# Reworked semaphore baselines and start-of-trip waits across SP, Pool, PE, ACT and DVE in the two-layer attention kernel

A Trainium2 kernel in raw Bass, reviewed for correctness before it was run.

## The reference

~~~python
import numpy as np
import jax
import jax.numpy as jnp
def _softmax(x, axis=-1):
    return jax.nn.softmax(x, axis=axis)
def _gelu(x):
    return jax.nn.gelu(x, approximate=True)
def _silu(x):
    return jax.nn.silu(x)
def _sigmoid(x):
    return jax.nn.sigmoid(x)
def _layernorm(x, axis=-1, eps=1e-5):
    m = jnp.mean(x, axis=axis, keepdims=True)
    v = jnp.var(x, axis=axis, keepdims=True)
    return (x - m) / jnp.sqrt(v + eps)
def _scatter_add(tgt, idx, src, axis=0):
    return tgt.at[idx].add(src)
def _segment_sum(src, seg, n):
    return jax.ops.segment_sum(src, seg, n)
kernel_name = 'mk_conv_preact_d2_conv_nchw256_cc35da'
def setup_inputs(seed: int = 0):
    np.random.seed(seed)
    _w = jnp.asarray
    def _rec_inputs():
        import jax
        import jax.numpy as jnp
        _gk = jax.random.key(seed)
        x = 7.22e-05 + 1 * jax.random.normal(jax.random.fold_in(_gk, 1), (8, 256, 64, 64), jnp.float32)
        return x
    x = _rec_inputs()
    def _L0_conv_setup():
        import jax, jax.numpy as jnp
        import numpy as np
        from jax import lax
        DIM = 8
        HEADS = 32
        SCALE = 5
        EPS = 1e-15
        def _conv2d(x, w, groups=1, pad=0):
            return lax.conv_general_dilated(x, w, window_strides=(1, 1), padding=[(pad, pad), (pad, pad)], dimension_numbers=('NCHW', 'OIHW', 'NCHW'), feature_group_count=groups)
        key = jax.random.key(seed)
        ks = jax.random.split(key, 5)
        B, C, H, W = (8, 256, 64, 64)
        td = HEADS * DIM
        x = jax.random.normal(ks[0], (B, C, H, W), jnp.float32)
        w_qkv = jax.random.normal(ks[1], (3 * td, C, 1, 1), jnp.float32) * 0.05
        w_dw = jax.random.normal(ks[2], (3 * td, 1, SCALE, SCALE), jnp.float32) * 0.05
        w_pw = jax.random.normal(ks[3], (3 * td, 3 * td // (3 * HEADS), 1, 1), jnp.float32) * 0.1
        w_proj = jax.random.normal(ks[4], (C, td * 2, 1, 1), jnp.float32) * 0.05
        return {'x': x, 'w_qkv': w_qkv, 'w_dw': w_dw, 'w_pw': w_pw, 'w_proj': w_proj}
    _L0_conv_all = _L0_conv_setup()
    _L0_conv_in = {k: v for k, v in _L0_conv_all.items() if k in ('w_qkv', 'w_dw', 'w_pw', 'w_proj', )}
    del _L0_conv_all
    def _L1_conv_setup():
        import jax, jax.numpy as jnp
        import numpy as np
        B, C, H, W = (8, 256, 64, 64)
        NH, D = (4, 64)
        BLKQ = BLKK = 64
        TOPK_RATIO = 0.1
        EPS = 1e-06
        def _sla_forward(x, qkv_w, out_w, proj_lw, proj_lb):
            Bn, Cn, Hn, Wn = x.shape
            L = Hn * Wn
            nQ, nK = (L // BLKQ, L // BLKK)
            T = max(1, int(TOPK_RATIO * nK))
            xf = x.reshape(Bn, Cn, L)
            qkv = jnp.einsum('oc,bcl->bol', qkv_w, xf)
            q, k, v = jnp.split(qkv, 3, axis=1)
            def to_bhld(t):
                return t.reshape(Bn, NH, D, L).transpose(0, 1, 3, 2)
            q, k, v = (to_bhld(q), to_bhld(k), to_bhld(v))
            qr = q.reshape(Bn, NH, nQ, BLKQ, D)
            kr = k.reshape(Bn, NH, nK, BLKK, D)
            vr = v.reshape(Bn, NH, nK, BLKK, D)
            qb = qr.mean(axis=3)
            kb = kr.mean(axis=3)
            blk_scores = jnp.einsum('bhnd,bhmd->bhnm', qb, kb)
            _, lut = jax.lax.top_k(blk_scores, T)
            idx = lut[..., None, None]
            kg = jnp.take_along_axis(kr[:, :, None], idx, axis=3)
            vg = jnp.take_along_axis(vr[:, :, None], idx, axis=3)
            kg = kg.reshape(Bn, NH, nQ, T * BLKK, D)
            vg = vg.reshape(Bn, NH, nQ, T * BLKK, D)
            scale = D ** (-0.5)
            s = jnp.einsum('bhnqd,bhnkd->bhnqk', qr, kg) * scale
            p = jax.nn.softmax(s, axis=-1)
            o_s = jnp.einsum('bhnqk,bhnkd->bhnqd', p, vg)
            c_q = jax.nn.softmax(q, axis=-1)
            c_k = jax.nn.softmax(k, axis=-1)
            c_kr = c_k.reshape(Bn, NH, nK, BLKK, D)
            kvb = jnp.einsum('bhmkd,bhmke->bhmde', c_kr, vr)
            ksum = c_kr.sum(axis=3)
            sel = jax.nn.one_hot(lut, nK, dtype=q.dtype).sum(axis=3)
            comp = 1.0 - sel
            kv_q = jnp.einsum('bhnm,bhmde->bhnde', comp, kvb)
            ks_q = jnp.einsum('bhnm,bhmd->bhnd', comp, ksum)
            c_qr = c_q.reshape(Bn, NH, nQ, BLKQ, D)
            num = jnp.einsum('bhnqd,bhnde->bhnqe', c_qr, kv_q)
            den = jnp.einsum('bhnqd,bhnd->bhnq', c_qr, ks_q)
            o_l = num / (den[..., None] + EPS)
            o_l = jnp.einsum('bhnqd,ed->bhnqe', o_l, proj_lw) + proj_lb
            o = (o_s + o_l).reshape(Bn, NH, L, D)
            o = o.transpose(0, 1, 3, 2).reshape(Bn, Cn, L)
            o = jnp.einsum('oc,bcl->bol', out_w, o)
            return o.reshape(Bn, Cn, Hn, Wn)
        key = jax.random.key(seed)
        k1, k2, k3, k4, k5 = jax.random.split(key, 5)
        x = jax.random.normal(k1, (B, C, H, W), dtype=jnp.float32)
        qkv_w = jax.random.normal(k2, (3 * C, C), dtype=jnp.float32) / np.sqrt(C)
        out_w = jax.random.normal(k3, (C, C), dtype=jnp.float32) / np.sqrt(C)
        proj_lw = jax.random.normal(k4, (D, D), dtype=jnp.float32) * 0.02
        proj_lb = jax.random.normal(k5, (D,), dtype=jnp.float32) * 0.02
        return {'x': x, 'qkv_w': qkv_w, 'out_w': out_w, 'proj_lw': proj_lw, 'proj_lb': proj_lb}
    _L1_conv_all = _L1_conv_setup()
    _L1_conv_in = {k: v for k, v in _L1_conv_all.items() if k in ('qkv_w', 'out_w', 'proj_lw', 'proj_lb', )}
    del _L1_conv_all
    return {
        "x": x,
        "L0_conv_w_qkv": _L0_conv_in["w_qkv"],
        "L0_conv_w_dw": _L0_conv_in["w_dw"],
        "L0_conv_w_pw": _L0_conv_in["w_pw"],
        "L0_conv_w_proj": _L0_conv_in["w_proj"],
        "L1_conv_qkv_w": _L1_conv_in["qkv_w"],
        "L1_conv_out_w": _L1_conv_in["out_w"],
        "L1_conv_proj_lw": _L1_conv_in["proj_lw"],
        "L1_conv_proj_lb": _L1_conv_in["proj_lb"],
    }
def reference(x, L0_conv_w_qkv, L0_conv_w_dw, L0_conv_w_pw, L0_conv_w_proj, L1_conv_qkv_w, L1_conv_out_w, L1_conv_proj_lw, L1_conv_proj_lb):
    import jax
    import jax.numpy as jnp
    def _L0_conv_ref(x, w_qkv, w_dw, w_pw, w_proj):
        import jax, jax.numpy as jnp
        import numpy as np
        from jax import lax
        DIM = 8
        HEADS = 32
        SCALE = 5
        EPS = 1e-15
        def _conv2d(x, w, groups=1, pad=0):
            return lax.conv_general_dilated(x, w, window_strides=(1, 1), padding=[(pad, pad), (pad, pad)], dimension_numbers=('NCHW', 'OIHW', 'NCHW'), feature_group_count=groups)
        B, C, H, W = x.shape
        td = HEADS * DIM
        qkv = _conv2d(x, w_qkv)
        agg = _conv2d(qkv, w_dw, groups=3 * td, pad=SCALE // 2)
        agg = _conv2d(agg, w_pw, groups=3 * HEADS)
        ms = jnp.concatenate([qkv, agg], axis=1)
        ms = ms.reshape(B, -1, 3 * DIM, H * W).transpose(0, 1, 3, 2)
        q, k, v = jnp.split(ms, 3, axis=-1)
        q = jax.nn.relu(q)
        k = jax.nn.relu(k)
        v = jnp.pad(v, ((0, 0), (0, 0), (0, 0), (0, 1)), constant_values=1.0)
        kv = jnp.einsum('bgnd,bgne->bgde', k, v)
        out = jnp.einsum('bgnd,bgde->bgne', q, kv)
        out = out[..., :-1] / (out[..., -1:] + EPS)
        out = out.transpose(0, 1, 3, 2).reshape(B, -1, H, W)
        return _conv2d(out, w_proj)
    def _L1_conv_ref(x, qkv_w, out_w, proj_lw, proj_lb):
        import jax, jax.numpy as jnp
        import numpy as np
        B, C, H, W = (8, 256, 64, 64)
        NH, D = (4, 64)
        BLKQ = BLKK = 64
        TOPK_RATIO = 0.1
        EPS = 1e-06
        def _sla_forward(x, qkv_w, out_w, proj_lw, proj_lb):
            Bn, Cn, Hn, Wn = x.shape
            L = Hn * Wn
            nQ, nK = (L // BLKQ, L // BLKK)
            T = max(1, int(TOPK_RATIO * nK))
            xf = x.reshape(Bn, Cn, L)
            qkv = jnp.einsum('oc,bcl->bol', qkv_w, xf)
            q, k, v = jnp.split(qkv, 3, axis=1)
            def to_bhld(t):
                return t.reshape(Bn, NH, D, L).transpose(0, 1, 3, 2)
            q, k, v = (to_bhld(q), to_bhld(k), to_bhld(v))
            qr = q.reshape(Bn, NH, nQ, BLKQ, D)
            kr = k.reshape(Bn, NH, nK, BLKK, D)
            vr = v.reshape(Bn, NH, nK, BLKK, D)
            qb = qr.mean(axis=3)
            kb = kr.mean(axis=3)
            blk_scores = jnp.einsum('bhnd,bhmd->bhnm', qb, kb)
            _, lut = jax.lax.top_k(blk_scores, T)
            idx = lut[..., None, None]
            kg = jnp.take_along_axis(kr[:, :, None], idx, axis=3)
            vg = jnp.take_along_axis(vr[:, :, None], idx, axis=3)
            kg = kg.reshape(Bn, NH, nQ, T * BLKK, D)
            vg = vg.reshape(Bn, NH, nQ, T * BLKK, D)
            scale = D ** (-0.5)
            s = jnp.einsum('bhnqd,bhnkd->bhnqk', qr, kg) * scale
            p = jax.nn.softmax(s, axis=-1)
            o_s = jnp.einsum('bhnqk,bhnkd->bhnqd', p, vg)
            c_q = jax.nn.softmax(q, axis=-1)
            c_k = jax.nn.softmax(k, axis=-1)
            c_kr = c_k.reshape(Bn, NH, nK, BLKK, D)
            kvb = jnp.einsum('bhmkd,bhmke->bhmde', c_kr, vr)
            ksum = c_kr.sum(axis=3)
            sel = jax.nn.one_hot(lut, nK, dtype=q.dtype).sum(axis=3)
            comp = 1.0 - sel
            kv_q = jnp.einsum('bhnm,bhmde->bhnde', comp, kvb)
            ks_q = jnp.einsum('bhnm,bhmd->bhnd', comp, ksum)
            c_qr = c_q.reshape(Bn, NH, nQ, BLKQ, D)
            num = jnp.einsum('bhnqd,bhnde->bhnqe', c_qr, kv_q)
            den = jnp.einsum('bhnqd,bhnd->bhnq', c_qr, ks_q)
            o_l = num / (den[..., None] + EPS)
            o_l = jnp.einsum('bhnqd,ed->bhnqe', o_l, proj_lw) + proj_lb
            o = (o_s + o_l).reshape(Bn, NH, L, D)
            o = o.transpose(0, 1, 3, 2).reshape(Bn, Cn, L)
            o = jnp.einsum('oc,bcl->bol', out_w, o)
            return o.reshape(Bn, Cn, Hn, Wn)
        return _sla_forward(x, qkv_w, out_w, proj_lw, proj_lb)
    def _gn(v, G=32, eps=1e-5):
        B_, C_, H_, W_ = v.shape
        g = v.reshape(B_, G, C_ // G, H_, W_)
        m = jnp.mean(g, axis=(2, 3, 4), keepdims=True)
        s = jnp.var(g, axis=(2, 3, 4), keepdims=True)
        return ((g - m) / jnp.sqrt(s + eps)).reshape(v.shape)
    def _ln_c(v, eps=1e-6):
        m = jnp.mean(v, axis=1, keepdims=True)
        s = jnp.var(v, axis=1, keepdims=True)
        return (v - m) / jnp.sqrt(s + eps)
    def _ln_t(v, eps=1e-5):
        m = jnp.mean(v, axis=-1, keepdims=True)
        s = jnp.var(v, axis=-1, keepdims=True)
        return (v - m) / jnp.sqrt(s + eps)
    def _to_tokens(v):
        B_, C_, H_, W_ = v.shape
        return v.reshape(B_, C_, H_ * W_).transpose(0, 2, 1)
    def _from_tokens(t, like):
        B_, C_, H_, W_ = like.shape
        return t.transpose(0, 2, 1).reshape(B_, C_, H_, W_)
    x = x + _L0_conv_ref(_gn(x), L0_conv_w_qkv, L0_conv_w_dw, L0_conv_w_pw, L0_conv_w_proj)
    x = x + _L1_conv_ref(_gn(x), L1_conv_qkv_w, L1_conv_out_w, L1_conv_proj_lw, L1_conv_proj_lb)
    return x
_drawn_inputs = setup_inputs
def setup_inputs(seed=0):
    import zlib
    import numpy as np
    out = dict(_drawn_inputs(seed))
    spreads = {}
    factors = {'L0_conv_w_dw': 7.886,
     'L0_conv_w_pw': 7.139,
     'L1_conv_proj_lw': 8.0,
     'L1_conv_proj_lb': 3.099}
    for name, (base, spread) in spreads.items():
        noise = np.random.default_rng([zlib.crc32(name.encode()), seed]).standard_normal(out[name].shape)
        drawn = base * np.exp(spread * noise) if base else spread * noise
        out[name] = jnp.asarray(drawn.astype(out[name].dtype))
    for name, factor in factors.items():
        out[name] = (out[name] * factor).astype(out[name].dtype)
    return out
~~~

## The kernel before

This version passed the check below.

Parts that the change does not touch are left out, as marked.

~~~python
from contextlib import ExitStack
import concourse.bass as bass
from concourse import mybir
F32 = mybir.dt.float32
I32 = mybir.dt.int32
U32 = mybir.dt.uint32
ALU = mybir.AluOpType
ACT = mybir.ActivationFunctionType
AX = mybir.AxisListType
P = 128
C, HH, WW = 256, 64, 64
L = HH * WW
KT = C // P
PL, R = 16, 16
PW = R + 1
PAD = PW * PW
CH = 512
NCH = L // CH
NH, D = 4, 64
NBLK = L // D
TOPK = 6
D1 = D + 1
KVW = D + 2 * D1
GN_EPS, ATT_EPS, LIN_EPS = 1e-5, 1e-15, 1e-6
I_QKV, I_CK, I_CV, I_SUM0, I_CQ, I_SUM1, I_ATT0, I_ATT1, I_PROJ, HALF_ITEMS = 0, 24, 32, 40, 58, 66, 82, 98, 114, 130
L0_ITEMS = 2 * HALF_ITEMS
D_ITEMS = KT * NCH
ITEMS = L0_ITEMS + 2 * D_ITEMS
IT = ITEMS // 2
SUM_ITEMS = (18, 16)
PAIRS = 48
PARTS = (1, 2, 0)
TAPS = 72
TP = 16
XADDS = 32
# ... lines 36 to 40 left out
class Order:
    def __init__(self, eng, sem, base, total):
        self.eng, self.sem, self.base, self.total, self.n = eng, sem, base, total, 0
    def after(self, ins):
        self.n += 1
        ins.then_inc(self.sem, 1)
        self.eng.wait_ge(self.sem, self.base + self.n)
    def close(self):
        assert self.n == self.total, (self.n, self.total)
def build(nc, x, w0, taps, wp, w1, wo, lw, lb, consts, out, n_batch):
    with ExitStack() as ctx:
        def sb(name, shape, dt=F32):
            return ctx.enter_context(nc.sbuf_tensor(name, shape, dt))
        def sem(name):
            return ctx.enter_context(nc.semaphore(name))
        W0 = sb("W0", [P, KT, 3 * C])
        WP = sb("WP", [P, 4, C])
        W1 = sb("W1", [P, KT, NH, 3 * D])
        WO = sb("WO", [P, NH, C])
        CST = sb("CST", [P, 2 * P + 4])
        ident, same8 = CST[:, 0:P], CST[:, P:2 * P]
        HALVES = CST[:, 2 * P:2 * P + 2]
        QSC = CST[:, 2 * P + 3:2 * P + 4]
        EPSV = CST[:, 2 * P + 2:2 * P + 3]
        SMALL = 192
        SM = sb("SM", [P, SMALL])
        X = sb("X", [P, KT, L])
        XN = sb("XN", [P, KT, L])
        ARENA = 31098
        arena = sb("arena", [P, ARENA])
        PS = ctx.enter_context(nc.psum_tensor("PS", [P, 8, CH], F32))
# ... lines 72 to 79 left out
        STATS = small.take(KT * 8 * 6).rearrange("p (k c s) -> p k c s", k=KT, c=8)
        MV = small.take(2 * KT)
        GM = small.take(2 * KT)
        DEV = small.take(KT)
        SQ = small.take(KT)
        VAR = small.take(KT)
        STD = small.take(KT)
        RSTD = small.take(KT)
        NBIAS = small.take(KT)
        KSUM = small.take(2)
        BIAS = small.take(KT)
        LB = small.take(1)
        MX = small.take(8)
        SU = small.take(8)
        RC = small.take(8)
        NM = small.take(2)
        DNQ = small.take(4)
        RNQ = small.take(4)
        MX8 = small.take(8 * NH)
        l0 = Region(arena, ARENA)
        RAW = [l0.take(PL * PAD) for _ in range(3)]
        AGG = [RAW[1][:, 0:L], l0.take(L), l0.take(L)]
        IN = [l0.take(2 * PAD) for _ in range(3)]
        OUTG = [l0.take(2 * 256) for _ in range(3)]
        TW = [l0.take(2 * CH) for _ in range(2)]
        DW = [l0.take(8 * TAPS) for _ in range(2)]
        KTS = [l0.take(2 * P) for _ in range(2)]
        VTS = [l0.take(2 * (P + 1)) for _ in range(2)]
        WN, WD = [l0.take(P) for _ in range(2)], [l0.take(P) for _ in range(2)]
        DN = [l0.take(CH) for _ in range(2)]
        ADD0 = DN
        l1 = Region(arena, ARENA)
        KVB = l1.take(NBLK * KVW)
        kvb = KVB.rearrange("p (m n) -> p m n", m=NBLK)
        QS = l1.take(L)
        OT = l1.take(2 * L)
        VN = [l1.take(8 * D1) for _ in range(2)]
        QBD = [l1.take(4 * P) for _ in range(2)]
        PR = [l1.take(TOPK * D) for _ in range(2)]
        PT = [l1.take(TOPK * D) for _ in range(2)]
        SG = [l1.take(8 * D) for _ in range(2)]
        ON = [l1.take(4 * D) for _ in range(2)]
        KVT = l1.take(D1)
        ADD1 = SG
        XBM = PR[0][:, 0:KT * NBLK].rearrange("p (k n) -> p k n", k=KT)
        QB, KB, SC = PT[0][:, 0:4 * NBLK], PT[1][:, 0:4 * NBLK], PR[1][:, 0:4 * NBLK]
        IDX = sb("IDX", [D, 8 * NH], I32)
        IU = sb("IU", [D, 8 * NH], U32)
        IDXR = l1.take(2 * 8 * NBLK)[0:1, :].bitcast(I32)
# ... lines 129 to 146 left out
        s_bias = sem("bias_summed")
        s_ld = sem("x_loaded")
        s_st = sem("x_stored")
        s_mv = sem("channel_stats")
        s_gm = sem("group_sums")
# ... lines 152 to 155 left out
        s_xnd = sem("xn_by_dve")
        s_it = [sem("item_for_act"), sem("item_for_dve")]
        s_free = [sem("bank_freed_by_act"), sem("bank_freed_by_dve")]
        s_zero = sem("zeros_set")
        s_taps = [sem(f"taps_loaded{i}") for i in range(2)]
        s_tw = sem("toeplitz_built")
        s_in = [sem(f"conv_in{i}") for i in range(3)]
        s_og = [sem(f"conv_out{i}") for i in range(3)]
        s_kv = sem("kv_summed")
        s_w2 = sem("kv_weights")
        s_qr = sem("q_relu")
        s_xp = sem("x_added_by_pool")
        s_xbm = sem("block_sums")
        s_qkb = sem("block_qk")
# ... lines 170 to 187 left out
        s_p = sem("scores_exp")
        s_a = sem("linear_scores")
        s_t = sem("probs_turned")
        s_pt = sem("probs_stored")
        s_o = sem("attended")
        s_on = sem("normalised")
        s_ont = sem("outputs_turned")
        s_one = sem("outputs_stored")
        s_settled = sem("settled")
        s_dve = sem("dve_order")
        s_dveb = sem("dve_order_tokens")
        s_dvec = sem("dve_order_attention")
        block = ctx.enter_context(nc.Block())
        def wait_emptied(eng, b, i):
            for e in range(2):
                eng.wait_ge(s_free[e], b * IT + 2 + count(i, e))
        def wait_filled(eng, b, i):
            eng.wait_ge(s_it[i % 2], b * IT + count(i, i % 2))
        def settle(eng):
            eng.sem_inc(s_settled, 1)
        @block.sync
        def _(sp):
            for dst, src in ((W0[:], w0), (WP[:], wp), (W1[:], w1), (WO[0:D], wo), (CST[:], consts),
                             (arena[0:D, 0:P], lw), (LB[0:D, :], lb)):
                sp.dma_start(dst, src).then_inc(s_w, 16)
            with sp.Fori(0, n_batch) as b:
                sp.wait_ge(s_st, b * 32)
                for kt in range(KT):
                    sp.dma_start(X[:, kt, :], x[bass.ds(b, 1), kt].rearrange("o p n -> (o p) n")).then_inc(s_ld, 16)
                def load_taps(t):
                    if t >= 2:
                        sp.wait_ge(s_tw, b * PAIRS + 4 * (t - 1))
                    g, j, hf = t // 6, PARTS[t % 6 // 2], t % 2
                    sp.dma_start(DW[t % 2], taps[j * 2 + g, hf]).then_inc(s_taps[t % 2], 16)
                def load_pair(n):
                    g, j, pr = n // 24, PARTS[n % 24 // 8], n % 8
                    if n % 4 == 0 and 1 <= n // 4 <= 10:
                        load_taps(n // 4 + 1)
                    if n >= 3:
                        wait_filled(sp, b, conv_item(n - 3))
                    if pr == 0:
                        settle(sp)
                        wait_emptied(sp, b, g * HALF_ITEMS + I_QKV + 8 * j + 7)
                    for a in range(2):
                        ch = 8 * (2 * pr + a)
                        sp.dma_start(IN[n % 3][:, a * PAD:(a + 1) * PAD],
                                     RAW[j][ch:ch + 8, :].rearrange("p (f n) -> p f n", f=PL)
                                     ).then_inc(s_in[n % 3], 16)
                def store_pair(n):
                    j, pr = PARTS[n % 24 // 8], n % 8
                    i = conv_item(n)
                    sp.wait_ge(s_free[i % 2], b * IT + 2 + count(i, i % 2))
                    for a in range(2):
                        ch = 8 * (2 * pr + a)
                        sp.dma_start(AGG[j][ch:ch + 8, :].rearrange("p (f n) -> p f n", f=PL),
                                     OUTG[n % 3][:, a * 256:(a + 1) * 256]).then_inc(s_og[n % 3], 16)
                load_taps(0)
                load_taps(1)
                for g in range(2):
                    for k in range(24 + 2):
                        if k < 24:
                            load_pair(24 * g + k)
                        if k >= 2:
                            store_pair(24 * g + k - 2)
                sp.wait_ge(s_idx, b + 1)
                sp.wait_ge(s_zero1, b + 1)
                for hp in range(2):
                    if hp == 1:
                        sp.wait_ge(s_one, b * 64 + 32)
                    for hl in range(2):
                        h = 2 * hp + hl
                        sp.dma_start(IDXR[:, hl * 8 * NBLK:(hl + 1) * 8 * NBLK].rearrange("o (n k) -> o n k", k=8),
                                     IDX[:, 8 * h:8 * h + 8]).then_inc(s_ir[hl], 16)
                    with sp.Fori(0, 2) as hl:
                        hd = b * NH + 2 * hp + hl
                        for gr in range(4):
                            sp.wait_ge(s_raw, hd * TP + 4 * (gr + 1))
                            v = VN[gr % 2].rearrange("p (t n) -> p t n", t=8)[:, :, 0:D]
                            blocks = kvb.rearrange("p (t u) n -> p t u n", u=2)[:, 8 * gr:8 * gr + 8]
                            for u in range(2):
                                for half in range(2):
                                    col = D + D1 * half
                                    sp.dma_start(blocks[D * half:D * (half + 1), :, u, col:col + D],
                                                 v[D * u:D * (u + 1)]).then_inc(s_vd[gr % 2], 16)
                sp.wait_ge(s_xp, (b + 1) * XADDS)
                settle(sp)
                sp.wait_ge(s_free[1], b * IT + 2 + count(ITEMS - 1, 1))
                for kt in range(KT):
                    sp.dma_start(out[bass.ds(b, 1), kt].rearrange("o p n -> (o p) n"), X[:, kt, :]).then_inc(s_st, 16)
            sp.wait_ge(s_st, 32 * n_batch)
        @block.gpsimd
        def _(pool):
            pool.wait_ge(s_bias, 2)
            with pool.Fori(0, n_batch) as b:
                pool.wait_ge(s_it[1], b * IT)
                pool.wait_ge(s_xp, b * XADDS)
                settle(pool)
                for j in range(3):
                    pool.memset(RAW[j], 0.0).then_inc(s_zero, 1)
                for s in range(2):
                    pool.memset(VTS[s].rearrange("p (u n) -> p u n", u=2)[:, :, P:P + 1], 1.0).then_inc(s_zero, 1)
                def toeplitz(n):
                    t = n // 4
                    if n % 4 == 0:
                        pool.wait_ge(s_taps[t % 2], b * 96 + 16 * (t // 2 + 1))
                    if n >= 2:
                        wait_filled(pool, b, conv_item(n - 2))
                    dw = DW[t % 2].rearrange("p (h n) -> p h n", h=8)
                    for a in range(2):
                        hh = 2 * (n % 4) + a
                        o = TW[n % 2][:, a * CH:(a + 1) * CH].rearrange("p (k c q) -> p k c q", k=4, c=8)
                        tap = dw[:, hh, 0:64].rearrange("p (k q) -> p k q", k=4)
                        tap = tap.unsqueeze(2).broadcast_to([P, 4, 8, 16])
                        mix = dw[:, hh, 64:72].unsqueeze(1).unsqueeze(3).broadcast_to([P, 4, 8, 16])
                        last = pool.tensor_tensor(o, tap, mix, ALU.mult)
                    last.then_inc(s_tw, 1)
                def add_to_x(n, i, buf, target):
                    pool.wait_ge(s_free[0], b * IT + 2 + count(i, 0))
                    pool.tensor_tensor(target, target, buf, ALU.add).then_inc(s_xp, 1)
                for g in range(2):
                    for n in range(24 * g, 24 * g + 24):
# ... lines 309 to 331 left out
                for hp in range(2):
                    with pool.Fori(0, 2) as hl:
# ... lines 334 to 342 left out
                        settle(pool)
                        def spread_q(quad, s):
                            src = QS[:, bass.ds(quad * 4 * D, 4 * D)].rearrange("p (n c) -> p n c", n=4)
                            pool.tensor_tensor(QBD[s].rearrange("p (n h c) -> p n h c", n=4, h=2),
                                               src.unsqueeze(2).broadcast_to([P, 4, 2, D]),
# ... lines 348 to 361 left out
        def _(pe):
# ... lines 363 to 373 left out
            with pe.Fori(0, n_batch) as b:
                def bank(i):
                    return PS[:, i % 4, :]
                def claim(i):
                    pe.wait_ge(s_free[i % 2], b * IT + i // 2 + 1)
                def hand(i, ins):
                    ins.then_inc(s_it[i % 2], 1)
                def group_sums(layer):
                    for k in range(2):
# ... lines 383 to 388 left out
                for g in range(2):
# ... lines 390 to 405 left out
                    def kv_sums(src, half, i0):
                        n_items = SUM_ITEMS[src]
                        def add_up(t):
                            i = i0 + t
                            pe.wait_ge(s_free[i % 2], b * IT + 2 + count(i, i % 2))
                            for u in range(2):
                                last = nc.tensor.matmul(PS[:, 4 + src, 0:P + 1], lhsT=KTS[t % 2][:, u * P:(u + 1) * P],
                                                        rhs=VTS[t % 2][:, u * (P + 1):(u + 1) * (P + 1)],
                                                        start=(t == 0 and u == 0), stop=(t == n_items - 1 and u == 1))
                            if t == n_items - 1:
                                last.then_inc(s_kv, 1)
                        for t in range(n_items):
                            claim(i0 + t)
                            for u in range(2):
                                nc.tensor.transpose(bank(i0 + t)[:, u * P:(u + 1) * P], half(1, 2 * t + u), ident)
                                last = nc.tensor.transpose(bank(i0 + t)[:, (2 + u) * P:(3 + u) * P],
                                                           half(2, 2 * t + u), ident)
                            hand(i0 + t, last)
                            if t >= 1:
                                add_up(t - 1)
                        add_up(n_items - 1)
                    def attend(src, i0):
                        pe.wait_ge(s_w2, b * 4 + 2 * g + src + 1)
                        for c in range(NCH):
                            q = chunk_of(RAW[0], c) if src == 0 else AGG[0][:, c * CH:(c + 1) * CH]
                            for i, w in ((i0 + 2 * c, WD[src]), (i0 + 2 * c + 1, WN[src])):
                                claim(i)
                                hand(i, nc.tensor.matmul(bank(i), lhsT=w, rhs=q, start=True, stop=True))
                    def wait_stored(n):
                        for k in range(3):
                            pe.wait_ge(s_og[k], b * 512 + 32 * ((n - k) // 3 + 1))
                    for j in range(3):
                        for c in range(NCH):
                            i = base + I_QKV + 8 * j + c
                            claim(i)
                            for kt in range(KT):
                                last = nc.tensor.matmul(bank(i), lhsT=W0[:, kt, (2 * j + g) * P:(2 * j + g + 1) * P],
                                                        rhs=XN[:, kt, c * CH:(c + 1) * CH],
                                                        start=(kt == 0), stop=(kt == KT - 1))
                            hand(i, last)
                    conv(base + I_CK, 24 * g)
                    conv(base + I_CV, 24 * g + 8)
                    wait_emptied(pe, b, base + I_QKV + 23)
                    kv_sums(0, raw_half, base + I_SUM0)
                    conv(base + I_CQ, 24 * g + 16)
                    wait_stored(24 * g + 15)
                    kv_sums(1, agg_half, base + I_SUM1)
                    pe.wait_ge(s_qr, b * 2 + g + 1)
                    attend(0, base + I_ATT0)
                    wait_stored(24 * g + 23)
                    attend(1, base + I_ATT1)
                    wait_emptied(pe, b, base + I_PROJ - 1)
                    for ot in range(KT):
                        for c in range(NCH):
                            i = base + I_PROJ + NCH * ot + c
                            claim(i)
# ... lines 462 to 484 left out
                for hp in range(2):
                    wait_emptied(pe, b, L0_ITEMS + D_ITEMS * hp - 1)
                    settle(pe)
                    with pe.Fori(0, 2) as hl:
                        hd = b * NH + 2 * hp + hl
                        def turn(p):
# ... lines 491 to 500 left out
                            for u in range(2):
                                t = 2 * (p % 4) + u
                                last = nc.tensor.matmul(PS[:, 7, 0:D1], lhsT=sg[:, (4 * u + 2) * D:(4 * u + 4) * D],
                                                        rhs=vn[:, t * D1:(t + 1) * D1],
                                                        start=(p == 0 and u == 0), stop=(p == TP - 1 and u == 1))
                            last.then_inc(s_tb, 1)
                        for p in range(TP):
# ... lines 508 to 526 left out
                        def offsets(n):
                            regs = [pe.value_load(IDXR[:, bass.ds(hl * (8 * NBLK) + n * 8 + j, 1)], min_val=0,
                                                  max_val=(NBLK - 1) * KVW) for j in range(TOPK)]
                            return regs
                        def turn_probs(m, u8):
                            pe.wait_ge(s_p, hd * NBLK + m + 1)
                            pe.wait_ge(s_a, hd * NBLK + m + 1)
                            for j in range(3):
                                last = nc.tensor.transpose(PS[:, 2 + u8 % 2, j * P:(j + 1) * P],
                                                           PR[u8 % 2][:, j * P:(j + 1) * P], ident)
                            last.then_inc(s_t, 1)
                        def apply(m, u8):
                            off = offsets(m)
                            pe.wait_ge(s_pt, hd * NBLK + m + 1)
                            o = PS[:, 4 + u8 // 4, (u8 % 4) * D1:(u8 % 4 + 1) * D1]
                            nc.tensor.matmul(o, lhsT=QBD[u8 // 4][:, (u8 % 4) * P:(u8 % 4 + 1) * P], rhs=KVT,
                                             start=True, stop=False)
                            for j in range(TOPK):
                                last = nc.tensor.matmul(o, lhsT=PT[u8 % 2][:, (j // 2) * P:(j // 2 + 1) * P],
                                                        rhs=KVB[:, bass.ds(off[j] + (D + D1 * (j % 2)), D1)],
                                                        start=False, stop=(j == TOPK - 1))
                            if u8 % 4 == 3:
                                last.then_inc(s_o, 1)
                        def turn_out(quad, s):
                            pe.wait_ge(s_on, hd * 16 + quad + 1)
                            pe.wait_ge(s_one, hd * 16 + quad)
                            for k in range(2):
                                last = nc.tensor.transpose(PS[:, 6, (2 * s + k) * P:(2 * s + k + 1) * P],
                                                           ON[s][:, k * P:(k + 1) * P], ident)
                            last.then_inc(s_ont, 1)
                        def step(n, u8, first, quad):
                            if u8 % 4 == 0:
                                pe.wait_ge(s_qbd, hd * 16 + quad + 1)
                            off = offsets(n)
                            q = QBD[u8 // 4][:, (u8 % 4) * P:(u8 % 4 + 1) * P]
                            for j in range(TOPK):
                                last = nc.tensor.matmul(PS[:, u8 % 2, j * D:(j + 1) * D], lhsT=q,
                                                        rhs=KVB[:, bass.ds(off[j], D)], start=True, stop=True)
                            last.then_inc(s_s, 1)
                            if not (first and u8 < 1):
                                turn_probs(n - 1, (u8 - 1) % 8)
                            if not (first and u8 < 2):
                                apply(n - 2, (u8 - 2) % 8)
                            if u8 % 4 == 3 and not (first and u8 == 3):
                                turn_out(quad - 1, (u8 // 4 + 1) % 2)
                        for u8 in range(8):
                            step(u8, u8, True, u8 // 4)
                        with pe.Fori(1, 8) as qq:
                            for u8 in range(8):
                                step(8 * qq + u8, u8, False, 2 * qq + u8 // 4)
                        turn_probs(63, 7)
                        apply(62, 6)
                        apply(63, 7)
                        turn_out(15, 1)
                        pe.wait_ge(s_one, hd * 16 + 16)
                    for ot in range(KT):
                        for c in range(NCH):
                            i = L0_ITEMS + D_ITEMS * hp + NCH * ot + c
                            claim(i)
                            for hh in range(2):
                                last = nc.tensor.matmul(bank(i), lhsT=WO[:, 2 * hp + hh, ot * P:(ot + 1) * P],
                                                        rhs=OT[:, hh * L + c * CH:hh * L + (c + 1) * CH],
                                                        start=(hh == 0), stop=(hh == 1))
                            hand(i, last)
        def empty_half(eng, e, b, g, copy, relu, between):
            base = g * HALF_ITEMS
            def conv(i0, n0, op):
                for pr in range(8):
                    i, n = i0 + pr, n0 + pr
                    if i % 2 == e:
                        wait_filled(eng, b, i)
                        eng.wait_ge(s_og[n % 3], b * 512 + 32 * (n // 3))
                        op(OUTG[n % 3], PS[:, i % 4, :]).then_inc(s_free[e], 1)
            def turned(i0, n_items):
                for t in range(n_items):
                    i = i0 + t
                    if i % 2 == e:
                        wait_filled(eng, b, i)
                        relu(KTS[t % 2], PS[:, i % 4, 0:2 * P])
                        copy(VTS[t % 2].rearrange("p (u n) -> p u n", u=2)[:, :, 0:P],
                             PS[:, i % 4, 2 * P:4 * P].rearrange("p (u n) -> p u n", u=2)).then_inc(s_free[e], 1)
            eng.wait_ge(s_zero, b * 6 + 5 + g)
            for j in range(3):
                for c in range(NCH):
                    i = base + I_QKV + 8 * j + c
                    if i % 2 == e:
                        wait_filled(eng, b, i)
                        copy(chunk_of(RAW[j], c), planes(PS[:, i % 4, :])).then_inc(s_free[e], 1)
            conv(base + I_CK, 24 * g, copy)
            conv(base + I_CV, 24 * g + 8, copy)
            turned(base + I_SUM0, SUM_ITEMS[0])
            between(0)
            conv(base + I_CQ, 24 * g + 16, relu)
            turned(base + I_SUM1, SUM_ITEMS[1])
            between(1)
        def x_chunk(layer, i):
            if layer == 0:
# ... lines 624 to 632 left out
        def _(act):
            def copy(o, i):
                return nc.scalar.activation(o, i, ACT.Copy)
            def relu(o, i):
                return nc.scalar.activation(o, i, ACT.Relu)
            act.wait_ge(s_wo, 1)
            for h in range(NH):
                last = copy(WO[D:P, h, :], PS[D:P, h // 2, (h % 2) * C:(h % 2 + 1) * C])
            last.then_inc(s_bias, 1)
            act.sem_inc(s_free[0], 2)
            with act.Fori(0, n_batch) as b:
                def normalise(layer):
                    act.wait_ge(s_var, b * 2 + layer + 1)
                    nc.scalar.activation(STD, VAR, ACT.Sqrt).then_inc(s_std, 1)
                    act.wait_ge(s_rstd, b * 2 + layer + 1)
                    for q in range(4):
                        dst, src = norm_chunk(layer, 1, q)
                        nc.scalar.activation(dst, src, ACT.Identity, bias=NBIAS[:, 1:2],
                                             scale=RSTD[:, 1:2]).then_inc(s_xna, 1)
                def chunk_for_pool(n, i, buf, bias):
                    wait_filled(act, b, i)
                    if n % 8 >= 2:
                        act.wait_ge(s_xp, b * XADDS + n - 1)
                    nc.scalar.activation(buf, PS[:, i % 4, :], ACT.Identity, bias=bias).then_inc(s_free[0], 1)
                normalise(0)
                for g in range(2):
                    empty_half(act, 0, b, g, copy, relu, lambda src: None)
                    act.wait_ge(s_xp, b * XADDS + 8 * g)
                    for src, i0 in enumerate((I_ATT0, I_ATT1)):
                        for c in range(NCH):
                            i = g * HALF_ITEMS + i0 + 2 * c
                            wait_filled(act, b, i)
                            act.wait_ge(s_free[1], b * IT + 2 + count(i - 3, 1))
                            nc.scalar.activation(DN[c % 2], PS[:, i % 4, :], ACT.Copy,
                                                 bias=ATT_EPS).then_inc(s_free[0], 1)
                    act.wait_ge(s_free[1], b * IT + 2 + count(g * HALF_ITEMS + I_PROJ - 1, 1))
                    for k in range(8):
                        chunk_for_pool(8 * g + k, g * HALF_ITEMS + I_PROJ + 2 * k, ADD0[k % 2], 0.0)
                normalise(1)
                act.wait_ge(s_qkb, b + 1)
                copy(QB[0:D, :], PS[0:D, 5, 0:4 * NBLK])
                copy(KB[0:D, :], PS[0:D, 6, 0:4 * NBLK]).then_inc(s_qkc, 1)
                act.wait_ge(s_zero1, b + 1)
                for hp in range(2):
                    act.wait_ge(s_xp, b * XADDS + 16 + 8 * hp)
                    settle(act)
                    with act.Fori(0, 2) as hl:
                        hd = b * NH + 2 * hp + hl
                        def store_turned(p):
                            act.wait_ge(s_tb, hd * TP + p + 1)
                            copy(kvb[:, 4 * p:4 * p + 4, 0:D],
                                 PS[:, 2 + p % 2, 2 * P:4 * P].rearrange("p (m n) -> p m n", m=4))
                            nc.scalar.activation(QS[:, p * 2 * P:(p + 1) * 2 * P], PS[:, 2 + p % 2, 0:2 * P], ACT.Copy,
                                                 scale=QSC).then_inc(s_tbe, 1)
                        for p in range(TP):
                            act.wait_ge(s_qp, hd * TP + p + 1)
                            if p % 4 == 0:
                                act.wait_ge(s_vd[p // 4 % 2], hd * 128 + 64 * (p // 8))
                            sg = SG[p % 2].rearrange("p (u s d) -> p u s d", u=2, s=4)
                            ps = PS[:, p % 2, 0:6 * D].rearrange("p (u s d) -> p u s d", u=2, s=3)
                            vn = VN[p // 4 % 2].rearrange("p (t n) -> p t n", t=8)
                            copy(sg[:, :, 0:4:2, :], ps[:, :, 0:2, :])
                            copy(vn[:, 2 * (p % 4):2 * (p % 4) + 2, 0:D], ps[:, :, 2, :]).then_inc(s_raw, 1)
                            act.wait_ge(s_sub, hd * TP + p + 1)
                            feat = sg[:, :, 1:4:2, :]
                            nc.scalar.activation(feat, feat, ACT.Exp).then_inc(s_exp, 1)
                            if p >= 2:
                                store_turned(p - 2)
                        store_turned(TP - 2)
                        store_turned(TP - 1)
                        def exp(n, u8):
                            act.wait_ge(s_nm, hd * NBLK + n + 1)
                            nc.scalar.activation(PR[u8 % 2][0:D, :], PS[0:D, u8 % 2, 0:TOPK * D], ACT.Exp,
                                                 bias=NM[0:D, u8 % 2:u8 % 2 + 1]).then_inc(s_p, 1)
                        def store_probs(m, u8):
                            act.wait_ge(s_t, hd * NBLK + m + 1)
                            copy(PT[u8 % 2], PS[:, 2 + u8 % 2, 0:TOPK * D]).then_inc(s_pt, 1)
                        exp(0, 0)
                        for u8 in range(1, 8):
                            exp(u8, u8)
                            store_probs(u8 - 1, u8 - 1)
                        with act.Fori(1, 8) as qq:
                            for u8 in range(8):
                                exp(8 * qq + u8, u8)
# ... lines 717 to 722 left out
        def _(dve):
# ... lines 724 to 728 left out
            nc.vector.tensor_copy(BIAS, PS[:, 2:4, 0]).then_inc(s_bias, 1)
            dve.sem_inc(s_free[1], 2)
            DVE_N = 2 * 6 + 4 + 4 * NCH + 3
            with dve.Fori(0, n_batch) as b:
                order = Order(dve, s_dve, b * DVE_N, DVE_N)
                def normalise(layer):
# ... lines 735 to 755 left out
                    for q in range(4):
                        dst, src = norm_chunk(layer, 0, q)
                        nc.vector.tensor_scalar(dst, src, GM[:, 0:1], RSTD[:, 0:1], ALU.subtract,
                                                ALU.mult).then_inc(s_xnd, 1)
                dve.wait_ge(s_ld, (b + 1) * 32)
                normalise(0)
                for g in range(2):
# ... lines 763 to 769 left out
                    for src, i0 in enumerate((I_ATT0, I_ATT1)):
                        for c in range(NCH):
                            i = g * HALF_ITEMS + i0 + 2 * c + 1
                            dve.wait_ge(s_free[0], b * IT + 2 + count(i - 1, 0))
                            order.after(nc.vector.reciprocal(DN[c % 2], DN[c % 2]))
                            wait_filled(dve, b, i)
# ... lines 776 to 781 left out
                    for k in range(8):
# ... lines 783 to 786 left out
                        ins.then_inc(s_free[1], 1)
                dve.wait_ge(s_xp, b * XADDS + 16)
                dve.wait_ge(s_free[1], b * IT + 2 + count(L0_ITEMS - 1, 1))
                normalise(1)
                dve.wait_ge(s_xna, b * 8 + 8)
# ... lines 792 to 808 left out
                for hp in range(2):
                    with dve.Fori(0, 2) as hl:
# ... lines 811 to 834 left out
                        def maxima(n, u8):
# ... lines 836 to 838 left out
                            copy(PR[u8 % 2][D:P, :], PS[D:P, u8 % 2, 0:TOPK * D]).then_inc(s_a, 1)
                        def normalise_out(quad, s):
                            o = PS[:, 4 + s, 0:4 * D1].rearrange("p (n c) -> p n c", n=4)
                            chain = hd * 32 + 2 * quad
                            dve.wait_ge(s_o, hd * 16 + quad + 1)
                            nc.vector.tensor_scalar(DNQ.unsqueeze(2), o[:, :, D:D1], EPSV, None,
                                                    ALU.add).then_inc(s_dvec, 1)
# ... lines 846 to 855 left out
                            last.then_inc(s_on, 1)
                        def store_out(quad, s):
                            dve.wait_ge(s_ont, hd * 16 + quad + 1)
                            copy(OT[:, bass.ds(hl * L + quad * 4 * D, 4 * D)],
                                 PS[:, 6, 2 * s * P:(2 * s + 2) * P]).then_inc(s_one, 1)
                        def step(n, u8, first, quad):
                            maxima(n, u8)
                            if u8 % 4 == 1 and not (first and u8 <= 5):
                                store_out(quad - 2, u8 // 4)
                            if u8 % 4 == 2 and not (first and u8 == 2):
                                normalise_out(quad - 1, (u8 // 4 + 1) % 2)
                        for u8 in range(8):
                            step(u8, u8, True, u8 // 4)
# ... lines 869 to 886 left out
def kernel(**inputs):
# ... lines 888 to 890 left out
    x = np.ascontiguousarray(inputs["x"])
    n_batch = x.shape[0]
    a = {"x": x.reshape(n_batch, KT, P, L)}
    perm = (24 * np.arange(32)[None, :, None] + 8 * np.arange(3)[:, None, None] + np.arange(8)).reshape(-1)
    w = np.asarray(inputs["L0_conv_w_qkv"])[perm, :, 0, 0]
# ... lines 896 to 919 left out
    for name, v in a.items():
        v = np.ascontiguousarray(v)
        arrays[f"in_{name}"] = v
        args.append(nc.dram_tensor(f"in_{name}", v.shape, mybir.dt.from_np(v.dtype), kind="ExternalInput").ap())
    out = nc.dram_tensor("out", (n_batch, KT, P, L), F32, kind="ExternalOutput").ap()
    build(nc, *args, out, n_batch)
    r = run(nc, [arrays], core_ids=[0])
    return r.results[0]["out"].reshape(n_batch, C, HH, WW)
~~~

## The change

The revision removes waits whose threshold is zero on the first trip. It primes `s_st` with 16 and each `s_og` with 32 and shifts their thresholds to match. It drops waits on `s_one`, `s_xp` and `s_vd` that earlier ordering already implies. Pool now starts a batch from the batch's X load instead of from the previous batch's item and add counters.

~~~diff
--- before.py
+++ after.py
@@ -209,10 +209,13 @@
         def _(sp):
             for dst, src in ((W0[:], w0), (WP[:], wp), (W1[:], w1), (WO[0:D], wo), (CST[:], consts),
                              (arena[0:D, 0:P], lw), (LB[0:D, :], lb)):
                 sp.dma_start(dst, src).then_inc(s_w, 16)
+            sp.sem_inc(s_st, 16)
+            for s in s_og:
+                sp.sem_inc(s, 32)
             with sp.Fori(0, n_batch) as b:
-                sp.wait_ge(s_st, b * 32)
+                sp.wait_ge(s_st, b * 32 + 16)
                 for kt in range(KT):
                     sp.dma_start(X[:, kt, :], x[bass.ds(b, 1), kt].rearrange("o p n -> (o p) n")).then_inc(s_ld, 16)
                 def load_taps(t):
                     if t >= 2:
@@ -273,15 +276,14 @@
                 settle(sp)
                 sp.wait_ge(s_free[1], b * IT + 2 + count(ITEMS - 1, 1))
                 for kt in range(KT):
                     sp.dma_start(out[bass.ds(b, 1), kt].rearrange("o p n -> (o p) n"), X[:, kt, :]).then_inc(s_st, 16)
-            sp.wait_ge(s_st, 32 * n_batch)
+            sp.wait_ge(s_st, 32 * n_batch + 16)
         @block.gpsimd
         def _(pool):
             pool.wait_ge(s_bias, 2)
             with pool.Fori(0, n_batch) as b:
-                pool.wait_ge(s_it[1], b * IT)
-                pool.wait_ge(s_xp, b * XADDS)
+                pool.wait_ge(s_ld, b * 32 + 16)
                 settle(pool)
                 for j in range(3):
                     pool.memset(RAW[j], 0.0).then_inc(s_zero, 1)
                 for s in range(2):
@@ -432,9 +434,9 @@
                                 claim(i)
                                 hand(i, nc.tensor.matmul(bank(i), lhsT=w, rhs=q, start=True, stop=True))
                     def wait_stored(n):
                         for k in range(3):
-                            pe.wait_ge(s_og[k], b * 512 + 32 * ((n - k) // 3 + 1))
+                            pe.wait_ge(s_og[k], b * 512 + 32 * ((n - k) // 3 + 2))
                     for j in range(3):
                         for c in range(NCH):
                             i = base + I_QKV + 8 * j + c
                             claim(i)
@@ -548,9 +550,10 @@
                             if u8 % 4 == 3:
                                 last.then_inc(s_o, 1)
                         def turn_out(quad, s):
                             pe.wait_ge(s_on, hd * 16 + quad + 1)
-                            pe.wait_ge(s_one, hd * 16 + quad)
+                            if not isinstance(quad, int) or quad > 0:
+                                pe.wait_ge(s_one, hd * 16 + quad)
                             for k in range(2):
                                 last = nc.tensor.transpose(PS[:, 6, (2 * s + k) * P:(2 * s + k + 1) * P],
                                                            ON[s][:, k * P:(k + 1) * P], ident)
                             last.then_inc(s_ont, 1)
@@ -594,9 +597,9 @@
                 for pr in range(8):
                     i, n = i0 + pr, n0 + pr
                     if i % 2 == e:
                         wait_filled(eng, b, i)
-                        eng.wait_ge(s_og[n % 3], b * 512 + 32 * (n // 3))
+                        eng.wait_ge(s_og[n % 3], b * 512 + 32 * (n // 3 + 1))
                         op(OUTG[n % 3], PS[:, i % 4, :]).then_inc(s_free[e], 1)
             def turned(i0, n_items):
                 for t in range(n_items):
                     i = i0 + t
@@ -656,9 +659,10 @@
                     nc.scalar.activation(buf, PS[:, i % 4, :], ACT.Identity, bias=bias).then_inc(s_free[0], 1)
                 normalise(0)
                 for g in range(2):
                     empty_half(act, 0, b, g, copy, relu, lambda src: None)
-                    act.wait_ge(s_xp, b * XADDS + 8 * g)
+                    if g:
+                        act.wait_ge(s_xp, b * XADDS + 8)
                     for src, i0 in enumerate((I_ATT0, I_ATT1)):
                         for c in range(NCH):
                             i = g * HALF_ITEMS + i0 + 2 * c
                             wait_filled(act, b, i)
@@ -685,9 +689,9 @@
                             nc.scalar.activation(QS[:, p * 2 * P:(p + 1) * 2 * P], PS[:, 2 + p % 2, 0:2 * P], ACT.Copy,
                                                  scale=QSC).then_inc(s_tbe, 1)
                         for p in range(TP):
                             act.wait_ge(s_qp, hd * TP + p + 1)
-                            if p % 4 == 0:
+                            if p % 4 == 0 and p >= 8:
                                 act.wait_ge(s_vd[p // 4 % 2], hd * 128 + 64 * (p // 8))
                             sg = SG[p % 2].rearrange("p (u s d) -> p u s d", u=2, s=4)
                             ps = PS[:, p % 2, 0:6 * D].rearrange("p (u s d) -> p u s d", u=2, s=3)
                             vn = VN[p // 4 % 2].rearrange("p (t n) -> p t n", t=8)
~~~

## The check

The check is the build for the chip, then a run in the instruction-level simulator with its race detector on. The run must end, and the outputs must be finite and agree with the reference within bounds. The ways it can end:

A. it passes
B. a data race: two accesses to the same memory (SBUF, PSUM or DRAM) that nothing orders, a PSUM bank conflict among them
C. a semaphore race: a wait that different increments can meet, or an increment or clear that is not ordered with a wait and can change what the wait sees
D. deadlock or hang: instructions wait on each other for ever, whether the build finds the cycle, the simulator stops, or the run times out
E. NaN or inf turns up in an output or on the way
F. wrong values: finite, but they differ from the reference by more than the check allows
G. a read of memory that was never written or still holds another tile's data, or an access out of bounds
H. the build refuses the kernel: no space, an operand or instruction that the hardware rules do not allow, or a check of the builder such as low-precision accumulation
I. the chip stops the program with an error

## The review, before the run

**Primed `s_st`.** SP adds 16 once, and each trip's two stores add 32. `sp.wait_ge(s_st, b * 32 + 16)` therefore needs every increment issued so far, and the last wait, `32 * n_batch + 16`, matches too. SP waits for the primed 16 before its first DMA on this semaphore, so the two sources cannot mix. Safe.

**Primed `s_og`.** There are 48 pairs over three semaphores, so 16 pairs of 32, or 512 per batch.
- Pair n needs 32 + 32·(n//3) beyond b·512. The new `32 * (n // 3 + 1)` is exactly that.
- In `wait_stored(15)`, k=0 gives 224 = 32 + 6·32, for pairs 0, 3, …, 15. k=1 gives 192 = 32 + 5·32.
- Pair n+3 cannot be stored until its `OUTG` writer has passed the wait for pair n, so no later store can stand in for an earlier one.
- The skill page on DMA advises that a DMA semaphore be 0 at first use. Here the primed value is a multiple of 16 and is observed before the first store, so only a strict tool rule would object.

**`turn_out`.** Only the Python integer 0 skips the wait. In the `qq` loop `quad` is a loop expression and still waits. The previous head ended with `pe.wait_ge(s_one, hd * 16 + 16)`, which is the dropped threshold. `s_on` also comes from DVE after its last `store_out`. Bank 6 is safe.

**ACT, `s_xp` for g=0.** Pool's old adds reach SP through `sp.wait_ge(s_xp, (b + 1) * XADDS)`. The order then runs through the stores, `s_st`, the loads and `dve.wait_ge(s_ld, (b + 1) * 32)` to `s_var` and ACT. The dropped wait is implied.

**ACT, `s_vd` at p=0 and p=4.** These protected `VN` from the previous head's DMA reads. PE reads the V columns those DMAs write, so it must know them complete within that head. It raises `s_qp` for the next head afterwards, and ACT waits for `s_qp`. The waits at p=8 and p=12 remain. PE's own `s_vd` wait is in lines not shown, so this is a small residual doubt.

**Pool's start, the least trusted place.** `pool.wait_ge(s_ld, b * 32 + 16)` replaces two waits on compute counters. SP starts two loads back to back, kt=0 and kt=1, each with `.then_inc(s_ld, 16)` and nothing between them. From a base of 32b the counter ends at 32b + 32, and Pool waits for the middle value.

Either load can supply that 16. On the chip it can even be a blend of partial engine counts from both. The Trainium skill's DMA page says completion is not FIFO per issuing engine, and that two DMAs in flight sharing one semaphore make an intermediate threshold ambiguous.

Pool does not read X at this point. Either load starting proves `s_st` reached 32b + 16, so the memsets of `RAW` and `VTS` are logically after the previous batch. The data argument holds whichever load finishes. The semaphore argument does not: no single increment is known to release the wait, so a detector that ties waits to increments has two candidates already at b=0.

Every other visible DMA semaphore avoids this. `s_taps`, `s_in`, `s_og` and `s_vd` are split by slot and waited at whole-slot totals, and DVE waits for all 32 on `s_ld`. Asking for `(b + 1) * 32` would have removed the ambiguity.

**Deadlock.** Pool waits for SP's load of batch b. SP waits for stores of batch b−1, which need Pool's adds of batch b−1. There is no cycle, and at b=0 the loads depend only on the primed 16.

**Numerics, shapes and space.** No operand, layout, address or arithmetic changes. `VTS` ones and `RAW` zeros are still set before `s_zero` releases the readers.

Chances: A 0.24, B 0.05, C 0.62, D 0.02, E 0.01, F 0.01, G 0.01, H 0.03, I 0.01.

Forecast: C

## The result

The version failed with a semaphore race.

~~~text
SemaphoreRace: Pool (I-626) waits for semaphore $103 x_loaded >= 16, which can be met by SP (I-77) (incremented it to 16) and also by SP (I-82) (incremented it to 32): on hardware the wait may pass after either.
~~~

## The repair

A later version passed the same check. Against the failing version:

~~~diff
--- before.py
+++ after.py
@@ -276,19 +276,19 @@
                 settle(sp)
                 sp.wait_ge(s_free[1], b * IT + 2 + count(ITEMS - 1, 1))
                 for kt in range(KT):
                     sp.dma_start(out[bass.ds(b, 1), kt].rearrange("o p n -> (o p) n"), X[:, kt, :]).then_inc(s_st, 16)
             sp.wait_ge(s_st, 32 * n_batch + 16)
         @block.gpsimd
         def _(pool):
             pool.wait_ge(s_bias, 2)
             with pool.Fori(0, n_batch) as b:
-                pool.wait_ge(s_ld, b * 32 + 16)
+                pool.wait_ge(s_ld, (b + 1) * 32)
                 settle(pool)
                 for j in range(3):
                     pool.memset(RAW[j], 0.0).then_inc(s_zero, 1)
                 for s in range(2):
                     pool.memset(VTS[s].rearrange("p (u n) -> p u n", u=2)[:, :, P:P + 1], 1.0).then_inc(s_zero, 1)
                 def toeplitz(n):
                     t = n // 4
                     if n % 4 == 0:
                         pool.wait_ge(s_taps[t % 2], b * 96 + 16 * (t // 2 + 1))
~~~

## Why

**The fault.** The cause is one changed wait at the head of Pool's batch loop, `pool.wait_ge(s_ld, b * 32 + 16)`. The increments it waits on come from SP's load loop. `KT` is 2, so each trip issues two DMAs, each with `.then_inc(s_ld, 16)`, and SP waits for nothing between them.

**Arithmetic.**
- Before trip b the counter `s_ld` stands at 32b.
- One finished load brings it to 32b + 16, and both bring it to 32b + 32.
- Pool's threshold is the middle value.

The tool names the threshold 16, which is b = 0. The semaphore is `x_loaded`, which is `s_ld`, and the two SP instructions are the two loads of that trip. One is reported as raising the counter to 16 and the other to 32.

**Why both can meet the wait.** SP issues the two loads in order, but nothing orders their completions, and nothing makes Pool reach its wait before the second increment. The wait may be released with one load done or with both done. The code does not say which, and that is what the message states. The Trainium skill's DMA page gives the hardware reason: DMAs in flight on one semaphore finish independently, so an intermediate count does not say which transfer has landed.

**The repair.** It changes only that line, to `pool.wait_ge(s_ld, (b + 1) * 32)`. The new threshold is the sum of all increments up to the end of trip b, so it is reached only when both loads are complete.

The next trip's loads cannot supply the count early. SP issues them after `sp.wait_ge(s_st, b * 32 + 16)` for that trip. That wait needs the stores of the current trip, and those follow `sp.wait_ge(s_xp, (b + 1) * XADDS)`, which needs Pool's adds from after this wait. DVE already waits for the same total in `dve.wait_ge(s_ld, (b + 1) * 32)`.

This cures the ambiguity and does not merely hide it, because the wait now has one meaning. The price is that Pool's memsets start after the second load as well.

**What is not at fault.** These parts of the change stand unaltered in the version that passed:
- the primed `s_st` and `s_og` with their shifted thresholds;
- the skipped `s_one` wait for quad 0;
- the `if g:` guard on `s_xp`;
- the `p >= 8` guard on `s_vd`.

Replacing the `s_it` and `s_xp` waits with a wait on `s_ld` is not at fault either, since the version that passed keeps it. Only the threshold was wrong.

**What is not settled.** The message covers only the first trip. By the arithmetic every later trip has the same ambiguity, but no printed message shows it. Giving each load its own semaphore should also remove the race (not run). The detector's internal rule is not shown beyond its message.

## On a chip

Probably only the checker objects in this kernel. Pool does not touch `X` at this point, and both loads are issued after `sp.wait_ge(s_st, b * 32 + 16)`, so the memsets follow the previous batch whichever load releases the wait. This rests on reading the code and was not run on a chip. A wait that may pass on either load, or on a mix of partial counts, could do harm where the waiter reads the loaded data.

## The review in hindsight

The review was right. The deciding step was to count the increments of one trip against the threshold: "From a base of 32b the counter ends at 32b + 32, and Pool waits for the middle value." It then kept two questions apart: whether the data are ordered, which they are, and whether one known increment releases the wait, which is not so. That separation led to C and not B. It also named the threshold the repair uses, and it placed the ambiguity at b=0, where the tool reported it.

One small flaw: "Every other visible DMA semaphore avoids this" claims more than the print shows. The waits on `s_in` and the PE wait on `s_vd` are in lines left out, so their thresholds could not be checked there.

## What to carry to other kernels

When a wait is moved to another semaphore, list every increment that can be in flight on it and check that the threshold is the total of an unordered group, not a value inside it. A count between the increments of two DMAs issued back to back on one semaphore does not say which has landed; check that the wait asks for the count before them plus both increments, or that a DMA waited on alone has its own semaphore. A wait whose data order holds either way can still be refused, as here, where the check objected that either of two increments could meet it.
